# A change to a kernel

A Trainium2 kernel in Tile for eight cores. Each change is traced through the code before it is run; then its result is given, and at the end why.

## The inputs

From the reference program:

~~~python
kernel_name = 'mk_audio_tower_d1_tok_audfeat512_r4_aff45f'
~~~

The reference program's inputs, by name, type and shape, before any split over the cores:

~~~text
x: bfloat16 [32, 256, 64]
L0_tok_W: bfloat16 [128, 320]
L0_tok_b: bfloat16 [128]
L0_tok_gamma: bfloat16 [128]
L0_tok_beta: bfloat16 [128]
L0_attn_qkv_w: bfloat16 [128, 384]
L0_attn_qkv_b: bfloat16 [384]
L0_attn_rpb: bfloat16 [16, 25]
L0_attn_proj_w: bfloat16 [128, 128]
L0_attn_proj_b: bfloat16 [128]
L0_ffn_Wg: bfloat16 [128, 8]
L0_ffn_bg: bfloat16 [8]
L0_ffn_W1: bfloat16 [8, 128, 512]
L0_ffn_b1: bfloat16 [8, 512]
L0_ffn_W2: bfloat16 [8, 512, 128]
L0_ffn_b2: bfloat16 [8, 128]
~~~

## The kernel

This version passes the check below. Lines that stand in the diff are not repeated here, as marked.

~~~python
from concourse import bass, mybir
from concourse.libnrt import PhysicalAddress, get_dma_mask_from_physical, logical_to_physical_core_id
A = mybir.AluOpType
F = mybir.ActivationFunctionType
# ... lines 5 to 11 stand in the diff
    return {"x": (("core_a", "core_b", "hbm"), None, None)}
def ov(ap, off, dims):
    return bass.AP(ap.tensor, ap.offset + off, [list(ap.ap[0])] + [list(d) for d in dims])
def slot_of(gi):
    return 4 * (gi // 4) + SLOT_OF[gi % 4]
def row(ap):
    return ap.rearrange("(o c) -> o c", o=1)
def kernel(tc, ins, outs):
    nc = tc.nc
    v, s, g, pe = nc.vector, nc.scalar, nc.gpsimd, nc.tensor
    out = outs[0]
    x = ins["x"]
    with tc.sbuf_pool(name="sb", bufs=1) as sb, tc.psum_pool(name="ps", bufs=1) as ps:
        def T(shape, dt=BF, name=None, bufs=1):
            return sb.tile(shape, dt, name=name, tag=name, bufs=bufs)
        def P(name, dt=F32):
            return ps.tile([128, 512] if dt == F32 else [128, 1024], dt, name=name, tag="mm", bufs=4)
        def P2(name):
            return ps.tile([128, 2, 512], F32, name=name, tag="big", bufs=2)
        with tc.manual_schedule():
            xs = T([128, 576], name="xs")
            xall = x[:, :, :].rearrange("b t d -> (b t d)")
            base = bass.AP(xall.tensor, xall.offset, [[512, 127], [1, 576]])
            nc.sync.dma_start(out=xs[0:127, :], in_=base)
            wn = T([128, 320], name="wn")
            nc.scalar.dma_start(out=wn[:], in_=ins["L0_tok_W"][:, :])
            nc.scalar.dma_start(out=xs[127:128, 0:512], in_=row(xall[127 * 512 : 128 * 512]))
            nc.gpsimd.dma_start(out=xs[127:128, 512:576], in_=row(xall[0:64]))
            s.preload_act_table_set("natural_log_exp_and_others")
            prow = T([8, 128], name="prow")
            nc.sync.dma_start(out=prow[0:1, :], in_=row(ins["L0_tok_b"][:]))
            nc.sync.dma_start(out=prow[1:2, :], in_=row(ins["L0_tok_gamma"][:]))
            nc.sync.dma_start(out=prow[2:3, :], in_=row(ins["L0_tok_beta"][:]))
            nc.sync.dma_start(out=prow[3:6, :], in_=ins["L0_attn_qkv_b"][:].rearrange("(a c) -> a c", a=3))
            nc.sync.dma_start(out=prow[6:7, :], in_=row(ins["L0_attn_proj_b"][:]))
            qkvw = T([128, 384], name="qkvw")
            nc.sync.dma_start(out=qkvw[:], in_=ins["L0_attn_qkv_w"][:, :])
            pw = T([128, 128], name="pw")
            nc.sync.dma_start(out=pw[:], in_=ins["L0_attn_proj_w"][:, :])
            wg = T([128, 8], name="wg")
            nc.sync.dma_start(out=wg[:], in_=ins["L0_ffn_Wg"][:, :])
            bg = T([128, 8], name="bg")
# ... lines 54 to 59 stand in the diff
            g.memset(idf[:], 0.0)
            g.affine_select(out=idf[:], in_=idf[:], pattern=[[-1, 128]], compare_op=A.not_equal, fill=1.0, base=0, channel_multiplier=1)
            rp = T([128, 25], name="rp")
            rsrc = ins["L0_attn_rpb"][:, :]
            g.dma_start(out=rp[:], in_=bass.AP(rsrc.tensor, rsrc.offset, [[0, 8], [25, 16], [1, 25]]))
            eps = T([128, 1], F32, name="eps")
# ... lines 66 to 71 stand in the diff
            v.tensor_copy(idb[:], idf[:])
            nidb = T([128, 128], name="nidb")
            v.tensor_scalar(nidb[:], idf[:], -1.0, None, A.mult)
            cen = T([128, 128], F32, name="cen")
            v.tensor_scalar(cen[:], idf[:], -1.0 / 128, None, A.add)
            ncen = T([128, 128], F32, name="ncen")
            v.tensor_scalar(ncen[:], cen[:], -1.0, None, A.mult)
            sel = T([16, 2], F32, name="sel")
            v.tensor_reduce(sel[:], ov(idf[0:16, 0:16], 0, [[1, 2], [2, 8]]), X.X, A.add)
            v.tensor_scalar(sel[:], sel[:], 0.125, None, A.mult)
            hs = T([128, 2, 32], name="hs")
            g.memset(hs[:], 1.0)
# ... lines 84 to 92 stand in the diff
            g.tensor_copy(rb[:, 0:13, :], ov(rp[:], 6, [[1, 13], [0, 63]]))
            for lo in (0, 64):
                for l in range(6):
                    g.tensor_copy(rb[lo : lo + 16, 0:13, l], rp[lo : lo + 16, 12 - l : 25 - l])
            for lo in (32, 96):
                for l in range(57, 63):
                    g.tensor_copy(rb[lo : lo + 16, 0:13, l], rp[lo : lo + 16, 62 - l : 75 - l])
            wp = ps.tile([128, 512], F32, name="wp", tag="big", bufs=2)
            for _ in range(6):
                pe.matmul(wp[:], warm[:, 0:128], warm[:], start=True, stop=True)
            tw = P("tw", BF)
            for k in range(3):
                n = 128 if k < 2 else 64
                pe.transpose(tw[0:n, 128 * k : 128 * k + 128], wn[:, 128 * k : 128 * k + n], idb[:])
            wT = T([128, 3, 128], name="wT")
            cols = T([128, 8], F32, name="cols")
            x2 = [T([128, 512], name=f"x2{h}") for h in range(2)]
            txs = []
            for h in range(2):
                tx8 = P(f"tx8{h}", BF)
                for j in range(8):
                    pe.transpose(tx8[:, 64 * j : 64 * j + 64], xs[64 * h : 64 * h + 64, 64 * j : 64 * j + 128], idb[64 * h : 64 * h + 64, 64 * h : 64 * h + 64])
                txs.append(tx8[:, 0:512].rearrange("p (a c) -> p c a", a=8))
            pt = P("pt", BF)
            pe.transpose(pt[:, 0:7], prow[0:7, :], idb[0:7, 0:7])
            for _ in range(2):
                pe.matmul(wp[:], warm[:, 0:128], warm[:], start=True, stop=True)
            v.tensor_copy(wT[:, 0:2, :], tw[:, 0:256].rearrange("p (a c) -> p a c", a=2))
            v.tensor_copy(wT[0:64, 2, :], tw[0:64, 256:384])
            v.tensor_copy(x2[0][:].rearrange("p (c a) -> p c a", a=8), txs[0])
            s.copy(x2[1][:].rearrange("p (c a) -> p c a", a=8), txs[1])
            v.tensor_copy(cols[:, 0:7], pt[:, 0:7])
            bst = T([128, 4, 6], F32, name="bst")
            for b in range(4):
                cp = P("cp")
                for k in range(3):
                    n = 128 if k < 2 else 64
                    o = 256 * (b % 2) + 2 * k
                    pe.matmul(cp[:, 0:252], wT[0:n, k, :], x2[b // 2][0:n, o : o + 252], start=(k == 0), stop=(k == 2))
                yo = 252 * (b % 2)
                s.activation(yf[:, b // 2, yo : yo + 252], cp[:, 0:252], F.Relu, bias=cols[:, 0:1])
                v.bn_stats(bst[:, b, :], yf[:, b // 2, yo : yo + 252])
            for h in range(2):
                g.tensor_copy(yb[:, h, 0:504], yf[:, h, 0:504])
            Ss = {}
            def bias(hf):
                S = Ss[hf] = P2("S")
                for a in range(2):
                    pe.matmul(S[:, a, 0:441], idb[:], rb[:, 7 * a : 7 * a + 7, :].rearrange("p j l -> p (j l)"), start=True, stop=False, skip_group_check=True)
            bias(0)
            bias(1)
            sm = T([128, 2], F32, name="sm")
            hs4 = T([128, 2, 4, 32], name="hs4")
            g.tensor_copy(hs4[:], ov(hs[:], 0, [[32, 2], [0, 4], [1, 32]]))
            wgf = T([128, 8], F32, name="wgf")
            g.tensor_copy(wgf[:], wg[:])
            dg = T([128, 136], F32, name="dg")
            g.tensor_copy(dg[:, 0:128], idf[:])
            pwg = T([128, 136], name="pwg")
            g.tensor_copy(pwg[:, 0:128], pw[:])
            bqs = T([128, 1], F32, name="bqs")
            sc = 8.0 ** -0.5
            g.tensor_scalar(bqs[:], cols[:, 3:4], sc, None, A.mult)
            v.bn_aggr(sm[:], bst[:])
            v.scalar_tensor_tensor(sm[:, 1:2], sm[:, 0:1], sm[:, 0:1], sm[:, 1:2], A.mult, A.add)
            tps = P("tps")
            pe.transpose(tps[0:2, 0:128], sm[:], idf[:])
            mine = T([2, 128], F32, name="mine")
            v.tensor_copy(mine[:], tps[0:2, 0:128])
            every = T([16, 128], F32, name="every")
            with tc.collective(replica_groups=GROUPS, shared_outs=[every[:]], sems=1) as cc:
                inc = cc.remote_dma_broadcast_einops(every[:], mine[:], remote_sem=cc.sems[0], repeat="R p c -> S (R p) c")
                cc.wait_inc(cc.sems[0], inc, acquire=[every[:]])
            w1 = T([128, 8, 512], name="w1")
            g.dma_start(out=w1[:], in_=ins["L0_ffn_W1"][:, :, :].rearrange("e h i -> h e i"))
            w2 = T([128, 8, 4, 128], name="w2")
            g.dma_start(out=w2[:], in_=ins["L0_ffn_W2"][:, :, :].rearrange("e (i c) h -> i e c h", c=4))
            es = T([128, 2, 128], name="es")
            te = P("te", BF)
            for par in range(2):
                pe.transpose(te[:, 128 * par : 128 * par + 128], hs4[:, par, :, :].rearrange("p r c -> p (r c)"), idb[:])
# ... lines 174 to 184 stand in the diff
            gp2 = P("gp2")
            pe.matmul(gp2[:, 0:8], pwTf[:], dg[:, 128:136], start=True, stop=True)
            s.copy(pwg[:, 128:136], gp2[:, 0:8])
            stp = P("stp")
            pe.matmul(stp[:, 0:2], every[:], sel[:], start=True, stop=True)
            st = T([128, 2], F32, name="st")
            v.tensor_copy(st[:], stp[:, 0:2])
            nv = T([128, 1], F32, name="nv")
            v.scalar_tensor_tensor(nv[:], st[:, 0:1], st[:, 0:1], st[:, 1:2], A.mult, A.subtract)
            s.activation(nv[:], nv[:], F.Ln, scale=-1.0, bias=eps[:])
            s.activation(nv[:], nv[:], F.Exp, scale=-0.5)
            acen = T([128, 128], name="acen")
            v.tensor_scalar(acen[:], cen[:], nv[:], cols[:, 1:2], A.mult, A.mult)
            ca = T([128, 1], F32, name="ca")
            v.tensor_tensor(ca[:], nv[:], cols[:, 1:2], A.mult)
            ncc = T([128, 1], F32, name="ncc")
            v.scalar_tensor_tensor(ncc[:], ca[:], st[:, 0:1], cols[:, 2:3], A.mult, A.subtract)
            ccen = T([128, 1], F32, name="ccen")
            dga = T([128, 136], F32, name="dga")
            cpbb = T([128, 128], F32, name="cpbb")
            cbt = T([128, 136], F32, name="cbt")
            npc = T([128, 1], F32, name="npc")
# ... lines 207 to 212 stand in the diff
                v.tensor_copy(ccen[:], ccp[:, 0:1])
            def token_const():
                cbp = P("cbp")
                pe.matmul(cbp[:, 0:136], cpbb[:], dg[:], start=True, stop=True)
                v.tensor_copy(cbt[:], cbp[:, 0:136])
            qkvs, prs, ps_, pns, pxs, h1s, xts, cbs = {}, {}, {}, {}, {}, {}, {}, {}
            xns, hps, rstds, qks, mxs = {}, {}, {}, {}, {}
            for h in range(2):
                qkvs[h] = T([128, 3, 504], name=f"qkv{h}")
                xns[h] = T([128, 504], name=f"xn{h}")
                prs[h] = T([128, 13, 504], name=f"pr{h}")
                pxs[h] = T([128, 13, 504], name=f"px{h}")
            def ln_h(hf, b):
                o = 252 * b
                hp = hps[hf, b] = P("hp")
                pe.matmul(hp[:, 0:252], acen[:], yb[:, hf, o : o + 252], start=True, stop=True)
            def ln_a(hf, b):
                hp = hps[hf, b]
                sq = T([128, 252], name="sq", bufs=2)
                s.activation(sq[:], hp[:, 0:252], F.Square, bias=ccen[:])
                pe.matmul(hp[:, 256:508], mo[:], sq[:], start=True, stop=True, skip_group_check=True)
            def ln_b(hf, b):
                hp = hps[hf, b]
                rstd = rstds[hf, b] = T([128, 252], F32, name="rstd", bufs=2)
                s.activation(rstd[:], hp[:, 256:508], F.Ln, bias=eps[:])
                s.activation(rstd[:], rstd[:], F.Exp, scale=-0.5)
            def ln_c(hf, b):
                o = 252 * b
                xn = xns[hf]
                v.scalar_tensor_tensor(xn[:, o : o + 252], hps[hf, b][:, 0:252], ccen[:], rstds[hf, b][:], A.add, A.mult)
                for i in range(2):
                    qk = qks[hf, b, i] = P("qk")
                    pe.matmul(qk[:, 0:252], qkvw[:, 128 * i : 128 * i + 128], xn[:, o : o + 252], start=True, stop=True)
                s.activation(qkvs[hf][:, 0, o : o + 252], qks[hf, b, 0][:, 0:252], F.Identity, bias=bqs[:], scale=sc)
            def ln_d(hf, b):
                o = 252 * b
                v.tensor_scalar(qkvs[hf][:, 1, o : o + 252], qks[hf, b, 1][:, 0:252], cols[:, 4:5], None, A.add)
            def val(hf):
                vv = P("vv")
                pe.matmul(vv[:, 0:504], qkvw[:, 256:384], xns[hf][:], start=True, stop=True)
                s.activation(qkvs[hf][:, 2, :], vv[:, 0:504], F.Identity, bias=cols[:, 5:6])
            def product(hf, b, a):
                pr, q0, k0, o = prs[hf], qkvs[hf][:, 0, :], qkvs[hf][:, 1, :], 252 * b
                nj, j0 = 7 - a, 7 * a
                g.tensor_tensor(ov(pr[:], 504 * j0 + o, [[504, nj], [246, 2], [1, 6]]), ov(q0, o, [[0, nj], [246, 2], [1, 6]]), ov(k0, o + j0, [[1, nj], [239, 2], [0, 6]]), A.mult)
                v.tensor_tensor(ov(pr[:], 504 * j0 + o + 6, [[504, nj], [1, 240]]), ov(q0, o + 6, [[0, nj], [1, 240]]), ov(k0, o + j0, [[1, nj], [1, 240]]), A.mult)
            def score(hf, b, a):
                S, pr, nj = Ss[hf], prs[hf], 7 - a
                for gi in (0, 2, 1, 3):
                    gi = gi + 4 * b
                    slot = slot_of(gi)
                    pb = 32 * (slot // 2)
                    pe.matmul(S[pb : pb + 32, a, 0 : 63 * nj].rearrange("p (j l) -> p j l", j=nj), hs[:, slot % 2, :], pr[:, 7 * a : 7 * a + nj, 63 * gi : 63 * gi + 63], start=False, stop=False, skip_group_check=True)
            def soft_a(hf):
                S = Ss[hf]
                mx = T([128, 63], name="mx", bufs=2)
                v.tensor_reduce(mx[:], S[:, :, 0:441].rearrange("p a (j l) -> p l a j", j=7), X.XY, A.max)
                mxs[hf] = mx
            def soft_m(hf):
                S, mx = Ss[hf], mxs[hf]
                for a in range(2):
                    pe.matmul(S[:, a, 0:441].rearrange("p (j l) -> p j l", j=7), nidb[:], ov(mx[:], 0, [[0, 7], [1, 63]]), start=False, stop=True, skip_group_check=True)
            def soft_e(hf):
                p_ = ps_[hf] = T([128, 2, 441], name="p_", bufs=2)
                s.activation(p_[:], Ss[hf][:, :, 0:441], F.Exp)
            def soft_s(hf):
                pf = ps_[hf][:].rearrange("p a c -> p (a c)")
                smp = P("smp")
                for j in range(13):
                    pe.matmul(smp[:, 0:63], idb[:], pf[:, 63 * j : 63 * j + 63], start=(j == 0), stop=(j == 12))
                ps_[hf, 1] = smp
            def soft_c(hf):
                pf = ps_[hf][:].rearrange("p a c -> p (a c)")
                rs = T([128, 63], name="rs", bufs=2)
                with nc.allow_low_precision("softmax weights are bf16"):
                    v.reciprocal(rs[:], ps_[hf, 1][:, 0:63])
                pn = pns[hf] = T([128, 13, 63], name="pn", bufs=2)
                v.tensor_tensor(pn[:], pf[:, 0:819].rearrange("p (j l) -> p j l", j=13), ov(rs[:], 0, [[0, 13], [1, 63]]), A.mult)
            def expand(hf, a, part):
                pn, px, nj = pns[hf], pxs[hf], 7 - a
                for slot in ORDER[4 * part : 4 * part + 4]:
                    gi = [k for k in range(8) if slot_of(k) == slot][0]
                    pb = 32 * (slot // 2)
                    ex = P("ex")
                    pe.matmul(ex[:, 0 : 63 * nj], es[pb : pb + 32, slot % 2, :], pn[pb : pb + 32, 7 * a : 7 * a + nj, :].rearrange("p j l -> p (j l)"), start=True, stop=True, tile_position=(pb, 0))
                    s.copy(px[:, 7 * a : 7 * a + nj, 63 * gi : 63 * gi + 63], ex[:, 0 : 63 * nj].rearrange("p (j l) -> p j l", j=nj))
            def weigh(hf, a, bs=(0, 1)):
# ... lines 300 to 309 stand in the diff
                for blk in range(4):
                    pe.matmul(tk[0:126, blk, 0:136], yf[:, hf, blk : blk + 501 : 4], dga[:], start=(blk % 2 == 0), stop=False, skip_group_check=True)
            def project(hf, a, blks):
# ... lines 313 to 319 stand in the diff
                st2 = T([126, 4, 6], F32, name=f"st2{hf}")
                mv2 = T([126, 4, 2], F32, name=f"mv2{hf}")
                for blk in range(4):
                    v.tensor_tensor(h1[:, blk, :], tk[0:126, blk, 0:136], cbt[0:126, :], A.add)
                for blk in range(4):
                    v.bn_stats(st2[:, blk, :], h1[:, blk, 0:128])
                for blk in range(4):
                    v.bn_aggr(mv2[:, blk, :], st2[:, blk, :])
                rs2 = T([126, 4], F32, name=f"rs2{hf}")
# ... lines 329 to 401 stand in the diff
                    lg0 = (arm.logical - rank) % 128
                    def phys(lg):
                        return logical_to_physical_core_id(lg, arm.node_id_4, trn_type="TRN2")
                    me, root = phys(lg0 + rank), phys(lg0)
                    assert me == arm.pa.phys
                    pa = PhysicalAddress.from_phys(root)
                    cc.remote_dma(
                        gath[hf][:, rank, :].bitcast(BF),
                        og[hf][:].rearrange("p a c -> p (a c)"),
                        remote_sem=cc.sems[hf],
                        pid=pa.pnc,
                        routing_id=pa.rid,
                        dma_engine_mask=get_dma_mask_from_physical(me, root),
                    )
                    if rank == 0:
                        total = sum(bin(get_dma_mask_from_physical(phys(lg0 + r), root)).count("1") for r in range(8))
                        cc.wait_inc(cc.sems[hf], total, acquire=[gath[hf][:]])
            def store(hf):
                of = out[:, :, :].rearrange("b t c -> (b t c)").rearrange("(r h p f) -> h p r f", r=8, h=2, p=126)
                gv = gath[hf][:].bitcast(BF)
                nc.sync.dma_start(out=of[hf, :, 0:4, :], in_=gv[:, 0:4, :])
                nc.sync.dma_start(out=of[hf, :, 4:8, :], in_=gv[:, 4:8, :])
            ln_h(0, 0)
            ln_h(0, 1)
            centre()
            ln_a(0, 0)
            ln_a(0, 1)
            ln_b(0, 0)
            ln_b(0, 1)
            ln_c(0, 0)
            ln_c(0, 1)
            ln_d(0, 0)
            product(0, 0, 0)
            product(0, 0, 1)
            ln_d(0, 1)
            val(0)
            ln_h(1, 0)
            ln_h(1, 1)
            ln_a(1, 0)
            ln_a(1, 1)
            ln_b(1, 0)
            ln_b(1, 1)
            score(0, 0, 0)
            score(0, 0, 1)
            product(0, 1, 0)
            score(0, 1, 0)
            product(0, 1, 1)
            score(0, 1, 1)
            soft_a(0)
            soft_m(0)
            soft_e(0)
            ln_c(1, 0)
            ln_c(1, 1)
            ln_d(1, 0)
            ln_d(1, 1)
            soft_s(0)
            product(1, 0, 0)
            soft_c(0)
            expand(0, 0, 0)
            val(1)
            product(1, 0, 1)
            product(1, 1, 0)
            expand(0, 0, 1)
            score(1, 0, 0)
            score(1, 0, 1)
            weigh(0, 0, (0,))
            product(1, 1, 1)
            expand(0, 1, 0)
            score(1, 1, 0)
            score(1, 1, 1)
            token_const()
            weigh(0, 0, (1,))
            soft_a(1)
            expand(0, 1, 1)
            soft_m(1)
            soft_e(1)
            residual(0)
            weigh(0, 1, (0,))
            soft_s(1)
            project(0, 0, (0, 1))
            soft_c(1)
            weigh(0, 1, (1,))
            expand(1, 0, 0)
            project(0, 0, (2, 3))
            project(0, 1, (0, 1))
            expand(1, 0, 1)
            project(0, 1, (2, 3))
# ... lines 489 to 524 stand in the diff
~~~

## The check

Each version is built for the chip and then run in the instruction-level simulator with its race detector on. The run must end, and the outputs must be finite and agree with the reference within bounds. A version can fail by a data race, a semaphore race, a deadlock, NaN or inf, wrong values, a read of memory that it has not written, or a refusal by the build. The simulator fills memory that was never written with NaN and refuses most reads of bytes that still belong to an earlier tile. Tile gives a tile its slot at its first write; tiles of one tag take their slots in the order in which the code first writes them, while other ready work may be reordered; a deadlock over slots is found when the kernel is built. The race detector takes semaphore waits and drains, with what follows from them, as order. Queue order serves between TensorE's matmuls and transposes, except in the row-tile case below; on another engine it does not order a compute instruction's write after an earlier compute instruction's read, whatever the distance. It also counts as data races, when nothing orders them, two engines on one PSUM bank and 32-partition quadrant, reads included; two matmuls from different row tiles of one tiling mode into one bank and quadrant; and two Pool instructions in which different Q7 cores both read or both write the same 16 partitions, the cores being counted from each operand's start partition. A wait on an engine's compute instruction covers its earlier compute instructions. Most reads of SBUF or PSUM bytes last written under another tensor's name are refused, padding included.

## Change 1, to the kernel above

~~~diff
--- before.py
+++ after.py
@@ -5,7 +5,13 @@
 X = mybir.AxisListType
 BF = mybir.dt.bfloat16
 F32 = mybir.dt.float32
+F16 = mybir.dt.float16
+I32 = mybir.dt.int32
+U16 = mybir.dt.uint16
+CAP = 224
+NSLOT = 8 * CAP
 GROUPS = [list(range(8))]
+ENGINES = [mybir.EngineType.PE, mybir.EngineType.Activation, mybir.EngineType.DVE]
 SLOT_OF = [0, 1, 3, 2]
 ORDER = (0, 2, 1, 3, 4, 6, 5, 7)
 def input_shard_spec():
@@ -54,6 +60,8 @@
             nc.sync.dma_start(out=bg[:], in_=row(ins["L0_ffn_bg"][:]).to_broadcast([128, 8]))
             b1n = T([8, 512], name="b1n")
             nc.sync.dma_start(out=b1n[:], in_=ins["L0_ffn_b1"][:, :])
+            b1r = T([1, 8, 512], name="b1r")
+            nc.sync.dma_start(out=b1r[:], in_=ins["L0_ffn_b1"][:, :].rearrange("(o e) i -> o e i", o=1))
             b2 = T([8, 128], name="b2")
             nc.sync.dma_start(out=b2[:], in_=ins["L0_ffn_b2"][:, :])
             idf = T([128, 128], F32, name="idf")
@@ -66,6 +74,8 @@
             v.memset(eps[:], 1e-5)
             warm = T([128, 512], name="warm")
             v.memset(warm[:], 0.0)
+            onesw = T([1, 256], name="onesw")
+            v.memset(onesw[:], 1.0)
             mo = T([128, 128], name="mo")
             v.memset(mo[:], 1.0 / 128)
             idb = T([128, 128], name="idb")
@@ -84,9 +94,38 @@
             for par in range(2):
                 g.affine_select(out=hs[:, par, :], in_=hs[:, par, :], pattern=[[-8, 32]], compare_op=A.is_ge, fill=0.0, base=128 * par, channel_multiplier=1)
                 g.affine_select(out=hs[:, par, :], in_=hs[:, par, :], pattern=[[8, 32]], compare_op=A.is_ge, fill=0.0, base=7 - 128 * par, channel_multiplier=-1)
+            ltb = T([126, 126], name="ltb")
+            onesb = T([126, 126], name="onesb")
+            tok = T([126, 8], F16, name="tok")
+            iot = T([126, 128], F16, name="iot")
+            expc = T([126, 8], F32, name="expc")
+            half = T([126, 64], F16, name="half")
+            repl = T([126, 8, 16], F16, name="repl")
+            idh = T([126, 126], F16, name="idh")
+            par_i = T([126, 1], I32, name="par_i")
+            par_f = T([126, 1], F32, name="par_f")
+            mks = [T([126, 2, 5, 8], name=f"mk{h}") for h in range(2)]
+            idxs = [T([128, NSLOT // 16 + 1], U16, name=f"idx{h}") for h in range(2)]
+            def dispatch_constants():
+                g.tensor_copy(idh[:], idf[0:126, 0:126])
+                g.memset(onesb[:], 1.0)
+                g.affine_select(out=ltb[:], in_=onesb[:], pattern=[[1, 126]], compare_op=A.is_gt, fill=0.0, base=0, channel_multiplier=-1)
+                g.iota(tok[:], [[0, 2], [126, 4]], base=0, channel_multiplier=1, allow_small_or_imprecise_dtypes=True)
+                g.iota(iot[:], [[1, 128]], base=0, channel_multiplier=0, allow_small_or_imprecise_dtypes=True)
+                g.iota(expc[:], [[CAP, 8]], base=0, channel_multiplier=0, allow_small_or_imprecise_dtypes=True)
+                g.memset(half[:], 1.0)
+                g.affine_select(out=half[:], in_=half[:], pattern=[[-2, 64]], compare_op=A.is_ge, fill=0.0, base=0, channel_multiplier=1)
+                g.affine_select(out=half[:], in_=half[:], pattern=[[2, 64]], compare_op=A.is_ge, fill=0.0, base=1, channel_multiplier=-1)
+                g.iota(par_i[:], [[0, 1]], base=0, channel_multiplier=1)
+                g.iota(repl[:], [[-1, 8], [1, 16]], base=0, channel_multiplier=0, allow_small_or_imprecise_dtypes=True)
+                for h in range(2):
+                    g.memset(mks[h][:, :, 4, :], 0.0)
+                    g.memset(idxs[h][:, NSLOT // 16 :], 0.0)
+                v.tensor_scalar(par_i[:], par_i[:], 1, 3, A.bitwise_and, A.logical_shift_left)
+                v.tensor_copy(par_f[:], par_i[:])
+                v.tensor_scalar(repl[:], repl[:], par_f[:], None, A.is_equal)
             yf = T([128, 2, 512], F32, name="yf")
             yb = T([128, 2, 512], name="yb")
-            pv = [T([128, 13, 512], name=f"pv{h}") for h in range(2)]
             gath = [T([126, 8, 256], F32, name=f"gath{h}") for h in range(2)]
             rb = T([128, 14, 63], name="rb")
             g.memset(rb[:, 13, :], -30000.0)
@@ -174,11 +213,14 @@
             pe.transpose(te[:, 256:384], pw[:], idb[:])
             for c in range(4):
                 pe.transpose(te[:, 512 + 8 * c : 520 + 8 * c], b1n[:].rearrange("e (i c) -> e c i", c=4)[:, c, :], idb[0:8, 0:8])
+            pe.transpose(te[:, 544:552], b2[:], idb[0:8, 0:8])
+            b2t = T([128, 8], F32, name="b2t")
             b1 = T([128, 4, 8], F32, name="b1")
             pwTf = T([128, 128], F32, name="pwTf")
             s.copy(pwTf[:], te[:, 256:384])
             s.copy(es[:], te[:, 0:256].rearrange("p (a c) -> p a c", a=2))
             s.copy(b1[:].rearrange("p c e -> p (c e)"), te[:, 512:544])
+            s.copy(b2t[:], te[:, 544:552])
             gp = P("gp")
             pe.matmul(gp[:, 0:8], cen[:], wgf[:], start=True, stop=True)
             s.copy(dg[:, 128:136], gp[:, 0:8])
@@ -207,6 +249,7 @@
             g.tensor_tensor(npc[:], cols[:, 6:7], ncc[:], A.subtract)
             g.tensor_copy(cpbb[:], npc[:].to_broadcast([128, 128]))
             g.tensor_scalar(dga[:], dg[:], ca[:], None, A.mult)
+            dispatch_constants()
             def centre():
                 ccp = P("ccp")
                 pe.matmul(ccp[:, 0:1], ncen[:], ncc[:], start=True, stop=True)
@@ -300,10 +343,9 @@
                 px, v0, nj, j0 = pxs[hf], qkvs[hf][:, 2, :], 7 - a, 7 * a
                 for b in bs:
                     o = 252 * b
-                    g.tensor_tensor(ov(pv[hf][:], 512 * j0 + o, [[512, nj], [246, 2], [1, 6]]), ov(px[:], 504 * j0 + o, [[504, nj], [246, 2], [1, 6]]), ov(v0, o + j0, [[1, nj], [239, 2], [0, 6]]), A.mult)
-                    v.tensor_tensor(ov(pv[hf][:], 512 * j0 + o + 6, [[512, nj], [1, 240]]), ov(px[:], 504 * j0 + o + 6, [[504, nj], [1, 240]]), ov(v0, o + j0, [[1, nj], [1, 240]]), A.mult)
+                    g.tensor_tensor(ov(px[:], 504 * j0 + o, [[504, nj], [246, 2], [1, 6]]), ov(px[:], 504 * j0 + o, [[504, nj], [246, 2], [1, 6]]), ov(v0, o + j0, [[1, nj], [239, 2], [0, 6]]), A.mult)
+                    v.tensor_tensor(ov(px[:], 504 * j0 + o + 6, [[504, nj], [1, 240]]), ov(px[:], 504 * j0 + o + 6, [[504, nj], [1, 240]]), ov(v0, o + j0, [[1, nj], [1, 240]]), A.mult)
             tks, lns = {}, {}
-            accs = [T([126, 4, 128], F32, name=f"acc{h}") for h in range(2)]
             def residual(hf):
                 tk4 = tks[hf] = P2("tk")
                 tk = tk4[:].rearrange("p a (b c) -> p (a b) c", b=2)
@@ -313,7 +355,7 @@
                 tk = tks[hf][:].rearrange("p a (b c) -> p (a b) c", b=2)
                 for blk in blks:
                     for j in range(7 * a, 13 if a else 7):
-                        pe.matmul(tk[0:126, blk, 0:136], pv[hf][:, j, blk : blk + 501 : 4], pwg[:], start=False, stop=(j == 12), skip_group_check=True)
+                        pe.matmul(tk[0:126, blk, 0:136], pxs[hf][:, j, blk : blk + 501 : 4], pwg[:], start=False, stop=(j == 12), skip_group_check=True)
             def norm2_a(hf):
                 tk = tks[hf][:].rearrange("p a (b c) -> p (a b) c", b=2)
                 h1 = h1s[hf] = T([126, 4, 136], F32, name=f"h1{hf}")
@@ -329,73 +371,172 @@
                 s.activation(rs2[:], mv2[:, :, 1], F.Ln, bias=eps[0:126, :])
                 s.activation(rs2[:], rs2[:], F.Exp, scale=-0.5)
                 lns[hf] = (mv2, rs2)
-            def norm2_b(hf):
+            lgs, mxs2, sls, flags, x2ns, wts, idx2s, hts, gt = {}, {}, {}, {}, {}, {}, {}, {}, {}
+            xgs, yts = {}, {}
+            for h in range(2):
+                xgs[h] = T([128, NSLOT + 16], name=f"xg{h}")
+                yts[h] = T([128, NSLOT], name=f"yt{h}")
+                idx2s[h] = T([128, 63], U16, name=f"idy{h}")
+                xts[h] = T([128, 504], name=f"xt{h}")
+            def select(hf):
+                h1, mk = h1s[hf], mks[hf]
+                rs2 = lns[hf][1]
+                lg = lgs[hf] = T([126, 4, 8], F32, name=f"lg{hf}")
+                v.tensor_tensor(lg[:], h1[:, :, 128:136], ov(rs2[:], 0, [[1, 4], [0, 8]]), A.mult)
+                v.tensor_tensor(lg[:], lg[:], ov(bg[0:126, :], 0, [[0, 4], [1, 8]]), A.add)
+                m12 = mxs2[hf] = T([126, 2, 4], F32, name=f"m12{hf}")
+                v.tensor_reduce(m12[:, 0, :], lg[:], X.X, A.max)
+                v.tensor_tensor(mk[:, 0, 0:4, :], lg[:], ov(m12[:], 0, [[1, 4], [0, 8]]), A.is_ge)
+                l2 = T([126, 4, 8], F32, name=f"l2{hf}")
+                v.scalar_tensor_tensor(l2[:], mk[:, 0, 0:4, :], -1e30, lg[:], A.mult, A.add)
+                v.tensor_reduce(m12[:, 1, :], l2[:], X.X, A.max)
+                v.tensor_tensor(mk[:, 1, 0:4, :], lg[:], ov(m12[:], 4, [[1, 4], [0, 8]]), A.is_ge)
+                rk = sls[hf] = P("rk")
+                sel_ = mk[:, 1, :, :].rearrange("p a e -> p (a e)")
+                pe.matmul(rk[0:126, 0:40], ltb[:], sel_, start=True, stop=False, skip_group_check=True)
+                for d in range(1, 5):
+                    pe.matmul(rk[0:126, 8 * d : 40], onesb[:], sel_[:, 0 : 40 - 8 * d], start=False, stop=(d == 4), skip_group_check=True)
+            def normalize(hf):
                 h1 = h1s[hf]
                 mv2, rs2 = lns[hf]
                 x2n = T([126, 4, 128], name=f"x2n{hf}")
+                tx = P("tx", BF)
                 for blk in range(4):
                     v.tensor_scalar(x2n[:, blk, :], h1[:, blk, 0:128], mv2[:, blk, 0:1], rs2[:, blk : blk + 1], A.subtract, A.mult)
-                tx = P("tx", BF)
-                for blk in range(4):
                     pe.transpose(tx[:, 126 * blk : 126 * blk + 126], x2n[:, blk, :], idb[0:126, 0:126])
-                xt = xts[hf] = T([128, 504], name=f"xt{hf}")
-                v.tensor_copy(xt[:], tx[:, 0:504])
-            def route(hf):
-                h1 = h1s[hf]
-                mv2, rs2 = lns[hf]
-                lg = T([126, 4, 8], F32, name=f"lg{hf}")
-                v.tensor_tensor(lg[:], h1[:, :, 128:136], ov(rs2[:], 0, [[1, 4], [0, 8]]), A.mult)
-                v.tensor_tensor(lg[:], lg[:], ov(bg[0:126, :], 0, [[0, 4], [1, 8]]), A.add)
-                m1 = T([126, 4], F32, name=f"m1{hf}")
-                v.tensor_reduce(m1[:], lg[:], X.X, A.max)
-                v.tensor_tensor(lg[:], lg[:], ov(m1[:], 0, [[1, 4], [0, 8]]), A.subtract)
-                ee = T([126, 4, 8], F32, name=f"ee{hf}")
-                s.activation(ee[:], lg[:], F.Exp)
-                l2 = T([126, 4, 8], F32, name=f"l2{hf}")
-                v.tensor_scalar(l2[:], lg[:], 0.0, -1e30, A.is_ge, A.mult)
-                v.tensor_tensor(l2[:], l2[:], lg[:], A.add)
-                m2 = T([126, 4], F32, name=f"m2{hf}")
-                v.tensor_reduce(m2[:], l2[:], X.X, A.max)
-                se = T([126, 4], F32, name=f"se{hf}")
-                v.tensor_reduce(se[:], ee[:], X.X, A.add)
-                v.reciprocal(se[:], se[:])
-                cb = cbs[hf] = T([126, 4, 8], F32, name=f"cb{hf}")
-                v.tensor_tensor(cb[:], lg[:], ov(m2[:], 0, [[1, 4], [0, 8]]), A.is_ge)
-                v.tensor_tensor(cb[:], cb[:], ee[:], A.mult)
-                v.tensor_tensor(cb[:], cb[:], ov(se[:], 0, [[1, 4], [0, 8]]), A.mult)
-            def bias2(hf):
-                cb = cbs[hf]
+                v.tensor_copy(xts[hf][:], tx[:, 0:504])
+            def slots(hf):
+                rk, mk = sls[hf], mks[hf]
+                sl = T([126, 4, 8], F32, name=f"sl{hf}")
+                rk4 = rk[0:126, 0:32].rearrange("p (a e) -> p a e", a=4)
+                v.tensor_scalar(sl[:], rk4, float(CAP), 8192.0, A.is_ge, A.mult)
+                v.tensor_tensor(sl[:], sl[:], ov(expc[:], 0, [[0, 4], [1, 8]]), A.add)
+                v.tensor_tensor(sl[:], rk4, sl[:], A.add)
+                fm = T([1, 1], F32, name=f"fm{hf}")
+                flag = flags[hf] = T([1, 1], I32, name=f"flag{hf}")
+                v.tensor_reduce(fm[:], rk[0:1, 32:40], X.X, A.max)
+                t2 = T([126, 2, 4, 8], F32, name=f"t2{hf}")
+                v.tensor_tensor(t2[:], mk[:, :, 0:4, :], ov(sl[:], 0, [[0, 2], [8, 4], [1, 8]]), A.mult)
+                s_ = T([126, 8], F32, name=f"s_{hf}")
+                v.tensor_reduce(s_[:].rearrange("p (a b) -> p a b", a=2), t2[:], X.X, A.add)
+                v.tensor_tensor(s_[:, 4:8], s_[:, 4:8], s_[:, 0:4], A.subtract)
+                si = T([126, 2, 8], I32, name=f"si{hf}")
+                v.tensor_copy(si[:, 0, :], s_[:])
+                v.tensor_scalar(si[:, 1, :], si[:, 0, :], 4, None, A.logical_shift_right)
+                v.tensor_scalar(si[:, 0, :], si[:, 0, :], 15, None, A.bitwise_and)
+                lh = T([126, 2, 8], F16, name=f"lh{hf}")
+                v.tensor_copy(lh[:], si[:])
+                ob = T([126, 8, 16], F16, name=f"ob{hf}")
+                v.tensor_tensor(ob[:], ov(iot[:], 0, [[0, 8], [1, 16]]), ov(lh[:], 0, [[1, 8], [0, 16]]), A.is_equal)
+                v.tensor_tensor(ob[:], ob[:], ov(tok[:], 0, [[1, 8], [0, 16]]), A.mult)
+                nq = NSLOT // 16
+                oa = T([126, 8, nq], F16, name=f"oa{hf}")
+                v.tensor_tensor(oa[:], ov(iot[:], 0, [[0, 8], [1, nq]]), ov(lh[:], 8, [[1, 8], [0, nq]]), A.is_equal)
+                ix = P("ix")
+                for k in range(8):
+                    pe.matmul(ix[0:nq, 0:16], oa[:, k, :], ob[:, k, :], start=(k == 0), stop=(k == 7))
+                ixr = T([nq, 8, 16], F16, name=f"ixr{hf}")
+                v.tensor_copy(ixr[:], ov(ix[0:nq, :], 0, [[0, 8], [1, 16]]))
+                ix2 = P("ix2")
+                pe.matmul(ix2[:, 0:nq], ixr[:].rearrange("p r c -> p (r c)"), idh[0:nq, 0:nq], start=True, stop=True)
+                v.tensor_copy(idxs[hf][:, 0:nq], ix2[:, 0:nq])
+                for k0, n in ((0, 672), (42, 672), (84, 449)):
+                    g.indirect_copy(xgs[hf][:, 16 * k0 : 16 * k0 + n], xts[hf][:], idxs[hf][:, k0 : k0 + (n + 15) // 16], True)
+                v.tensor_scalar(flag[:], fm[:], float(CAP) + 0.5, None, A.is_ge)
+                sc16 = T([126, 8], F16, name=f"sc{hf}")
+                v.tensor_scalar(sc16[:], s_[:], float(NSLOT - 1), None, A.min)
+                wy = T([126, 8, 63], F16, name=f"wy{hf}")
+                v.tensor_tensor(wy[:], ov(half[:], 0, [[0, 8], [1, 63]]), ov(sc16[:], 0, [[1, 8], [0, 63]]), A.mult)
+                iy = P("iy")
+                for k in range(8):
+                    pe.matmul(iy[0:63, 0:16], wy[:, k, :], repl[:, k, :], start=(k == 0), stop=(k == 7))
+                iyr = T([63, 8, 16], F16, name=f"iyr{hf}")
+                v.tensor_copy(iyr[:], ov(iy[0:63, :], 0, [[0, 8], [1, 16]]))
+                iy2 = P("iy2")
+                pe.matmul(iy2[:, 0:63], iyr[:].rearrange("p r c -> p (r c)"), idh[0:63, 0:63], start=True, stop=True)
+                v.tensor_copy(idx2s[hf][:], iy2[:, 0:63])
+            ees = {}
+            def weights(hf):
+                lg, m12 = lgs[hf], mxs2[hf]
+                lm = T([126, 4, 9], F32, name=f"lm{hf}")
+                v.tensor_tensor(lm[:, :, 0:8], lg[:], ov(m12[:], 0, [[1, 4], [0, 8]]), A.subtract)
+                v.tensor_tensor(lm[:, :, 8], m12[:, 1, :], m12[:, 0, :], A.subtract)
+                ee = ees[hf] = T([126, 4, 9], F32, name=f"ee{hf}")
+                s.activation(ee[:], lm[:], F.Exp)
+                w = wts[hf] = T([126, 2, 4], F32, name=f"w{hf}")
+                v.tensor_reduce(w[:, 0, :], ee[:, :, 0:8], X.X, A.add)
+                v.reciprocal(w[:, 0, :], w[:, 0, :])
+                v.tensor_tensor(w[:, 1, :], ee[:, :, 8], w[:, 0, :], A.mult)
+            def wcol(e, c):
+                return w1[:, e, :].rearrange("p (i c) -> p c i", c=4)[:, c, :]
+            def up(hf, e):
+                ht = hts[hf, e] = T([128, 4, CAP], name="hs_", bufs=3)
+                rhs = xgs[hf][:, CAP * e : CAP * e + CAP]
+                for q in range(2):
+                    fp = P("fp")
+                    for c in (2 * q, 2 * q + 1):
+                        o = CAP * (c % 2)
+                        if q == 0:
+                            pe.matmul(fp[:, o : o + CAP], b1r[0:1, e, :].rearrange("p (i c) -> p c i", c=4)[:, c, :], onesw[0:1, 0:CAP], start=(c == 0), stop=False, skip_group_check=True)
+                        pe.matmul(fp[:, o : o + CAP], wcol(e, c), rhs, start=(q == 1 and c == 2), stop=True, skip_group_check=True)
+                    if q == 0:
+                        s.activation(ht[:, 0:2, :], fp[:, 0 : 2 * CAP].rearrange("p (a c) -> p a c", a=2), F.Gelu_apprx_tanh)
+                    else:
+                        for c in (2, 3):
+                            s.activation(ht[:, c, :], fp[:, CAP * (c - 2) : CAP * (c - 1)], F.Gelu_apprx_tanh, bias=b1[:, c, e : e + 1])
+            def down(hf, e):
+                ht = hts[hf, e]
+                yp = P2("yp")
+                for c in range(4):
+                    pe.matmul(yp[:, 0, 0:CAP], w2[:, e, c, :], ht[:, c, :], start=(c == 0), stop=(c == 3))
+                v.tensor_scalar(yts[hf][:, CAP * e : CAP * e + CAP], yp[:, 0, 0:CAP], b2t[:, e : e + 1], None, A.add)
+            accs = [T([126, 4, 128], F32, name=f"acc{h}") for h in range(2)]
+            og = [T([126, 4, 128], name=f"og{h}") for h in range(2)]
+            def combine(hf):
+                yg = T([128, 1008], name=f"yg{hf}")
+                g.indirect_copy(yg[:], yts[hf][:], idx2s[hf][:], True)
+                tr = P("tr", BF)
+                w = wts[hf]
+                for blk in range(4):
+                    for k in range(2):
+                        cbk = 4 * k + blk
+                        pe.transpose(tr[0:126, 128 * cbk : 128 * cbk + 128], yg[:, cbk : cbk + 1001 : 8], idb[:])
+                for blk in range(4):
+                    v.scalar_tensor_tensor(accs[hf][:, blk, :], tr[0:126, 128 * blk : 128 * blk + 128], w[:, 0, blk : blk + 1], h1s[hf][:, blk, 0:128], A.mult, A.add)
+                    v.scalar_tensor_tensor(og[hf][:, blk, :], tr[0:126, 512 + 128 * blk : 640 + 128 * blk], w[:, 1, blk : blk + 1], accs[hf][:, blk, :], A.mult, A.add)
+            def dense(hf):
+                cb = T([126, 4, 8], F32, name="cb")
+                v.tensor_tensor(cb[:], mks[hf][:, 1, 0:4, :], ees[hf][:, :, 0:8], A.mult)
+                v.tensor_tensor(cb[:], cb[:], ov(wts[hf][:], 0, [[1, 4], [0, 8]]), A.mult)
                 ct = P("ct")
                 for blk in range(4):
                     pe.transpose(ct[0:8, 126 * blk : 126 * blk + 126], cb[:, blk, :], idf[0:126, 0:126])
-                cbT = T([8, 504], name=f"cbT{hf}")
+                cbT = T([8, 504], name="cbT")
                 v.tensor_copy(cbT[:], ct[0:8, 0:504])
                 yb2 = P("yb2")
                 for blk in range(4):
                     pe.matmul(yb2[0:126, 128 * blk : 128 * blk + 128], cbT[:, 126 * blk : 126 * blk + 126], b2[:], start=(blk == 0), stop=True, skip_group_check=True)
-                v.tensor_tensor(accs[hf][:], yb2[0:126, :].rearrange("p (a c) -> p a c", a=4), h1s[hf][:, :, 0:128], A.add)
-            hts = {}
-            ys = {}
-            def up(hf, e, c):
-                if c == 0:
-                    hts[hf, e] = T([128, 4, 504], name="ht", bufs=3)
-                ht = hts[hf, e]
-                fp = P("fp")
-                lhs = w1[:, e, :].rearrange("p (i c) -> p c i", c=4)[:, c, :]
-                pe.matmul(fp[:, 0:504], lhs, xts[hf][:], start=True, stop=True)
-                s.activation(ht[:, c, :], fp[:, 0:504], F.Gelu_apprx_tanh, bias=b1[:, c, e : e + 1])
-            og = [T([126, 4, 128], name=f"og{h}") for h in range(2)]
-            def down(hf, e, c):
-                ht, cb, acc = hts[hf, e], cbs[hf], accs[hf]
-                if c == 0:
-                    ys[hf, e] = P2("y2")
-                yp = ys[hf, e][0:126, 0, :].rearrange("p (a c) -> p a c", a=4)
-                for blk in range(4):
-                    pe.matmul(yp[:, blk, :], ht[:, c, 126 * blk : 126 * blk + 126], w2[:, e, c, :], start=(c == 0 and blk == 0), stop=(c == 3), skip_group_check=True)
-                if c == 3:
+                acc = accs[hf]
+                v.tensor_tensor(acc[:], yb2[0:126, :].rearrange("p (a c) -> p a c", a=4), h1s[hf][:, :, 0:128], A.add)
+                for e in range(8):
+                    ht = T([128, 4, 504], name="ht", bufs=2)
+                    for c in range(4):
+                        fp = P("fd")
+                        pe.matmul(fp[:, 0:504], wcol(e, c), xts[hf][:], start=True, stop=True)
+                        s.activation(ht[:, c, :], fp[:, 0:504], F.Gelu_apprx_tanh, bias=b1[:, c, e : e + 1])
+                    yp = P2("yd")[0:126, 0, :].rearrange("p (a c) -> p a c", a=4)
+                    for c in range(4):
+                        for blk in range(4):
+                            pe.matmul(yp[:, blk, :], ht[:, c, 126 * blk : 126 * blk + 126], w2[:, e, c, :], start=(c == 0 and blk == 0), stop=(c == 3), skip_group_check=True)
                     for blk in range(4):
                         dst = og[hf][:, blk, :] if e == 7 else acc[:, blk, :]
                         v.scalar_tensor_tensor(dst, yp[:, blk, :], cb[:, blk, e : e + 1], acc[:, blk, :], A.mult, A.add)
+            def fallback(hf):
+                with tc.If(flagv[hf] > 0):
+                    dense(hf)
+            flagv = {}
+            def load_flag(hf):
+                flagv[hf] = nc.values_load(flags[hf][:], engines=ENGINES, min_val=0, max_val=1)
             def ship(cc, hf):
                 for arm in tc.SwitchCoreId([mybir.EngineType.Pool], n=512):
                     rank = arm.logical % 8
@@ -489,36 +630,44 @@
             weigh(1, 0, (0,))
             norm2_a(0)
             expand(1, 1, 0)
-            norm2_b(0)
+            select(0)
+            normalize(0)
             residual(1)
-            route(0)
             weigh(1, 0, (1,))
+            slots(0)
+            expand(1, 1, 1)
             project(1, 0, (0, 1, 2, 3))
-            expand(1, 1, 1)
-            for c in range(4):
-                up(0, 0, c)
             weigh(1, 1, (0,))
             weigh(1, 1, (1,))
-            bias2(0)
             project(1, 1, (0, 1, 2, 3))
+            weights(0)
             norm2_a(1)
-            for c in range(4):
-                up(0, 1, c)
-                down(0, 0, c)
-            norm2_b(1)
-            route(1)
+            select(1)
+            weights(1)
+            up(0, 0)
+            normalize(1)
+            up(0, 1)
+            down(0, 0)
+            slots(1)
             for h in range(2):
                 g.memset(gath[h][:], 0.0)
-            bias2(1)
-            seq = [(h, e) for h in range(2) for e in range(8)]
+            for e in range(2, 8):
+                up(0, e)
+                down(0, e - 1)
             with tc.collective(replica_groups=GROUPS, shared_outs=[gath[0][:], gath[1][:]], sems=2) as cc:
-                for i, (h, e) in enumerate(seq):
-                    if i == 0:
-                        continue
-                    for c in range(4):
-                        if i < 15:
-                            up(*seq[i + 1], c)
-                        down(h, e, c)
-                    if e == 7:
-                        ship(cc, h)
-                        store(h)
+                up(1, 0)
+                down(0, 7)
+                combine(0)
+                load_flag(0)
+                load_flag(1)
+                fallback(0)
+                ship(cc, 0)
+                store(0)
+                for e in range(1, 8):
+                    up(1, e)
+                    down(1, e - 1)
+                down(1, 7)
+                combine(1)
+                fallback(1)
+                ship(cc, 1)
+                store(1)
~~~

### Trace

**Step 1. The diff in order.**
- Constants: `CAP = 224`, `NSLOT = 1792`, and an engine list of PE, ACT and DVE.
- `b1r` [1,8,512] and `onesw` [1,256] are new; a DMA and a memset fill them.
- Dispatch constants, masks `mk` [126,2,5,8] and index tiles [128,113] are new; `pv` goes.
- `te` gains columns 544:552, copied to `b2t`.
- `weigh` multiplies in place in `px`; `project` reads `pxs`.
- `norm2_b`, `route`, `bias2` and the dense `up`/`down` become `select`, `normalize`, `slots`, `weights`, sparse `up`/`down`, `combine`, and `dense` under `tc.If`.
- The tail is reordered. PSUM tags remain `mm` (4 × 1 bank) and `big` (2 × 2 banks).

**Step 2. Space.** Out: `pv`, 2 × 13312 B = 26624 B, and one `ht` buffer, 4032 B. In, roughly: `xg` 7232, `yt` 7168, `b1r` 8192, `hs_` 5376, `yg` 4032, `oa` 3584, `wy` 2016, and about 5000 of small tiles. Net growth is near 12 KB. Adding the visible tiles gives about 197 KB, dominated by `pr` and `px` (52.4 KB), `gath` 16.4 KB, and `w1` and `w2` 16.4 KB. The Trainium skill gives about 208 KiB usable per partition, 212992 B. The margin is some 15 KB, so space is not the fault.

**Step 3. In-place `weigh`.** Is a product read before it is written, or overwritten by a later `expand`? Pool covers columns o..o+5 and o+246..o+251; DVE covers o+6..o+245. They are disjoint, and each instruction's output equals its input address by address. Block b=0 needs gi 0..3. `ORDER[0:4]` = 0,2,1,3 are the slots of gi 0,1,3,2, so part 0 fills columns 0..251. In the tail, `expand(1,1,0)` and `expand(1,1,1)` both precede `weigh(1,1,...)`, and rows 7..12 are apart from rows 0..6 of `weigh(1,0,...)`. `project` reads blk..blk+500 in steps of 4; the last index is 503 of 504, so the narrower row suffices.

**Step 4. Ranks.** `ltb[k,m]` is 1 where m−k > 0, so the first matmul counts earlier partitions in a block. `onesb` adds blocks 0..4−d to columns 8d..39. At d=1, sel columns 0..31 go to 8..39; at d=4, columns 0..7 go to 32..39. Block 4 of `mk` is zero by `g.memset(mks[h][:, :, 4, :], 0.0)`, so columns 32..39 hold whole counts on every partition. Only the first matmul has `start=True`, over all 40 columns; the rest accumulate on set bits.

**Step 5. Slots.** `s_` is top1's slot, and (top1+top2) minus top1. The index k = 4·choice+blk agrees with `tok`'s [[0,2],[126,4]], whose value 126·blk+p is the column written by `normalize`. A rank of 224 or more adds 8192; its high part is at least 512, so it matches none of `iot`'s 112 values. Token numbers to 503 and slots to 1791 are exact in fp16. `ix[q,c]` is the token at slot 16q+c. `ixr` repeats it eight times, so `ix2` puts it at partition 16r+c, column q for each Pool core. Empty slots give token 0, a legal column.

**Step 6. Gather bounds.** The three copies cover 0..671, 672..1343 and 1344..1792. Index columns are 0..41, 42..83 and 84..112; column 112 is the memset zero. The last output column, 1792, lies inside `xg`'s 1808. The unwritten columns 1793..1807 are read by no line: `up(.,7)` ends at 1791. The operands all start at partition 0, so no two Pool cores share partitions.

**Step 7. Return index.** `half` selects q = p//2. `repl` is 1 at c = k + 8·(p&1). The position is 16·(p//2)+8·(p&1)+k = 8p+k. `combine` reads `cbk : cbk + 1001 : 8`, at cbk=7 the columns 7..1007 of 1008. Overflow slots are clipped to 1791, which is within `yt`. First choices land at 128·blk and second at 512+128·blk, as the two DVE lines read them.

**Step 8. `up` accumulation.** For q=0, c=0's bias matmul has `start=True`. The Trainium skill's PSUM text says this clears the whole bank's written bits, so c=1's bias in columns 224..447 overwrites and its weights add. The c=0 sum is already complete by then, so clearing comes before both. For q=1, c=2 starts and c=3 finds clear bits and overwrites; both biases come through the activation. The K=1 and K=128 matmuls both begin at row 0, hence are not different row tiles of one mode. `b1r` and `wcol` use the same (i c) split.

**Step 9. PSUM slots.** Can `rk` of half 1 strangle `mm`? It lives from `select(1)` to `slots(1)`, across two `fp`, `tx` and two more `fp`. A strict rotation would give the fifth tile `rk`'s bank. PE would then wait at `up(0,1)`, with `down(0,0)` behind it and the DVE reads of `rk` behind that, a cycle. But slots come from a free pool: one stays with `rk`, and the first `fp` is freed by its Gelu, which needs nothing later. Three banks suffice. In `slots`, `rk` is read by `sl` and `fm` before `ix`; `iy` finds room. For `big`, `tk(0)` and `tk(1)` are drained by both `norm2_a` calls before `down(0,0)`.

**Step 10. Flag and fallback.** The count comparison is ≥ 224.5; 224 ranks 0..223 fit exactly. `flag` is written in `slots` before `load_flag`. `dense` uses only PE, ACT and DVE, the three engines in `ENGINES`. It writes `accs` before reading it, and every tile it reads exists. If not taken, `og` is already complete from `combine`, ahead of `ship`. How the builder lowers the If inside the collective is not printed, so no fault is drawn from it.

**Step 11. Weights and order across cores.** `lm` writes columns 0:8 and 8, all nine read by Exp. First weight 1/sum and second exp(m2−m1)/sum equal the former `cb`. Bias b2 enters through `b2t` per output partition, then is weighted, as formerly by `cbT`. Pool's `combine(1)` follows `ship(cc, 0)`; rank 0's wait there needs only the half-0 sends of the eight cores, its own included, which wait for none of rank 0's later work.

**Step 12. Operands.** Each tensor_tensor takes at most one PSUM input (`rk4` with `sl`). Pool touches no PSUM. Matmul pairs agree in dtype: bf16 for `ltb`/`sel_`, fp16 for `oa`/`ob`, `ixr`/`idh`, `wy`/`repl`. `tr` is bf16 like `yg` and fills exactly one bank.

**Step 13. Weighing.** No fault was followed to its end. The riskiest new access is the indirect copy through computed indices, closed by the memset of column 112 and the `min` with `NSLOT - 1`. The residual risk is the conditional inside the collective and the slot pool during `select(1)`..`slots(1)`. The forecast is a pass.

Verdict before the run: it passes the check (chance of passing: 70 in 100).

### Result

The version deadlocked.

~~~text
concourse.bass_interp.DeadlockException: Deadlock detected!
Tile w1_937 (needed by I-938, InstTensorReduce from kernel.py::467) is waiting for a slot of tag 'w1' (without tag= or offset=, a tile's tag is its name) of pool 'sb' (bufs=1); all of that tag's slots are held by w1_304.
If the tiles on a line above must be live at the same time, raise bufs= for their tag or give some of them another tag.
Core 0, ins I-939, InstReciprocal from kernel.py::468 deadlocked waiting for instruction I-938, InstTensorReduce from kernel.py::467 to complete in instruction I-939
Core 0, ins I-940, InstTensorTensor from kernel.py::469 deadlocked waiting for instruction I-939, InstReciprocal from kernel.py::468 to complete in instruction I-940
Core 0, ins I-955, InstTensorScalarPtr from kernel.py::405 deadlocked waiting for instruction I-940, InstTensorTensor from kernel.py::469 to start in instruction I-955
Core 0, ins I-956, InstMatmult from kernel.py::406 deadlocked waiting for instruction I-955, InstTensorScalarPtr from kernel.py::405 to complete in instruction I-956
Core 0, ins I-957, InstTensorScalarPtr from kernel.py::405 deadlocked waiting for instruction I-955, InstTensorScalarPtr from kernel.py::405 to start in instruction I-957
Core 0, ins I-958, InstMatmult from kernel.py::406 deadlocked waiting for instruction I-957, InstTensorScalarPtr from kernel.py::405 to complete in instruction I-958
Core 0, ins I-958, InstMatmult from kernel.py::406 deadlocked waiting for instruction I-956, InstMatmult from kernel.py::406 to start in instruction I-958
Core 0, ins I-959, InstTensorScalarPtr from kernel.py::405 deadlocked waiting for instruction I-957, InstTensorScalarPtr from kernel.py::405 to start in instruction I-959
Core 0, ins I-960, InstMatmult from kernel.py::406 dead
~~~

## Trying a fix

The message says that `w1_937`, needed by I-938, the `InstTensorReduce` at line 467, waits for the only slot of tag `w1`, held by `w1_304`. Line 467 is the sum in `weights`; its output is `T([126, 2, 4], F32, name=f"w{hf}")`. For hf=1 the name is `w1`, already used by the [128,8,512] FFN weights, and `T` uses the name as tag with bufs=1. Those weights are still read by `up(1, e)` and `dense(1)`. `up(1, e)` needs `xgs[1]`, filled through `slots(1)`, whose DVE work follows I-938: a cycle. I-939 and I-940, then `normalize(1)` at lines 405 and 406, queue behind it. The message is cut after I-959 and the start of I-960. Both tensors must live together, so the small tile needs its own tag. No other printed `{hf}` or `{h}` name meets a fixed name.

~~~diff
--- before.py
+++ after.py
@@ -464,5 +464,5 @@
                 ee = ees[hf] = T([126, 4, 9], F32, name=f"ee{hf}")
                 s.activation(ee[:], lm[:], F.Exp)
-                w = wts[hf] = T([126, 2, 4], F32, name=f"w{hf}")
+                w = wts[hf] = T([126, 2, 4], F32, name=f"wgt{hf}")
                 v.tensor_reduce(w[:, 0, :], ee[:, :, 0:8], X.X, A.add)
                 v.reciprocal(w[:, 0, :], w[:, 0, :])
~~~

With tags `wgt0` and `wgt1`, each used once, I-938 waits for no slot and `weights(1)`, `normalize(1)` and `slots(1)` can proceed. The new tag adds 32 B of data per partition before padding, small against the 15 KB margin. `combine` and `dense` reach the tile through `wts`, so no reader changes. The deadlock was met before the conditional, the indirect copies and the tail could be checked, so a second fault may show there. Chance of passing: 66 in 100.

The patched version passed the check.

The run confirms that the deadlock is gone and that the conditional, the indirect copies and the tail, which the forecast held open, pass the check; it does not show whether the branch into `dense` was taken, and the patched version was not run on a chip. The patch cures the fault: the expert weights and the gate weights of half 1 now have separate slots. It gives up no overlap and no part of the change, only a little SBUF for the new tile, and no other printed place needs mending.

## Why change 1 failed

The rule is that tiles of one tag in a pool share its `bufs` slots, and when all of them are held, a new tile's first write waits until a tile holding one has had its last use. The helper brings it into play by passing `tag=name` with `bufs=1`. Before the change no printed name with an index in it expanded to that of the expert weights: `route` used `lg`, `m1`, `ee`, `l2`, `m2`, `se` and `cb`, so `w1` had its slot to itself.

On a chip. The build stops while the instructions are being ordered, so no program exists and nothing reaches a chip.

The trace in hindsight. Step 11 is where the fault lay. It checked the arithmetic of `weights` and never the tile's name, `name=f"w{hf}"`. Step 1 looked only at the PSUM tags `mm` and `big`, and step 9 tested slots only there. It was assumed without checking that every new SBUF name was fresh.

The call order on DVE, `weights(1)` before `slots(1)`, shows that the older tile still awaits the reads of `up(1, e)` when the new one is first written. For half 0 the name is "w0", which nothing else printed uses, so a look at `hf` = 0 alone would have found nothing.

Step 3 also has a small slip: slots 0, 2, 1, 3 belong to gi 0, 3, 1, 2, not 0, 1, 3, 2. The set is the same, so its conclusion stands. Step 11 also speaks of rank 0's wait in `ship(cc, 0)` as something Pool's `combine(1)` could stand behind. Here `cc.wait_inc` only declares the count and holds no engine; later accesses of `gath[0]`, such as those in `store(0)`, wait for it, so the conclusion that nothing hangs there stands. The code on which step 13 put its residual risk, the PSUM slots from `select(1)` to `slots(1)` and the conditional inside the collective, is unchanged in the patched version, which passed, so the check finds no fault in either place.

To carry over. When a change adds tiles whose names are formatted from an index and whose tag is the name, expand each name for every index and compare it with all the tile names of that pool. A match under `bufs=1` makes the new tile's first write wait for the older tile's last use.
